# A change to a kernel

A Trainium2 kernel in raw Bass. Each change is traced through the code before it is run; then its result is given, and at the end why.

## The inputs

From the reference program:

~~~python
kernel_name = 'mk_conv_preact_d2_conv_nchw64_7ad1c0'
_drawn_inputs = setup_inputs
def setup_inputs(seed: int = 0):
    np.random.seed(seed)
    _w = jnp.asarray
    def _rec_inputs():
        import jax
        import jax.numpy as jnp
        _gk = jax.random.key(seed)
        x = -7.109e-05 + 0.9999 * jax.random.normal(jax.random.fold_in(_gk, 1), (16, 64, 256, 256), jnp.float32)
        return x
    x = _rec_inputs()
    def _L0_conv_setup():
        import jax, jax.numpy as jnp
        import numpy as np
        N_HEADS = 4
        key = jax.random.key(seed)
        k1, k2, k3 = jax.random.split(key, 3)
        x = jax.random.normal(k1, (16, 64, 256, 256), dtype=jnp.float32)
        weight_re = jax.random.normal(k2, (4, 16, 16, 32, 17), dtype=jnp.float32) * 0.01
        weight_im = jax.random.normal(k3, (4, 16, 16, 32, 17), dtype=jnp.float32) * 0.01
        bias = jnp.zeros((64, 1, 1), dtype=jnp.float32)
        return {'x': x, 'weight_re': weight_re, 'weight_im': weight_im, 'bias': bias}
    _L0_conv_all = _L0_conv_setup()
    _L0_conv_in = {k: v for k, v in _L0_conv_all.items() if k in ('weight_re', 'weight_im', 'bias', )}
    del _L0_conv_all
    def _L1_conv_setup():
        import jax, jax.numpy as jnp
        import numpy as np
        M_PER_GROUP = 16
        EPS = 0.001
        key = jax.random.key(seed)
        x = jax.random.normal(key, (32, 64, 64, 256), dtype=jnp.float32)
        return {'x': x}
    _L1_conv_all = _L1_conv_setup()
    _L1_conv_in = {k: v for k, v in _L1_conv_all.items() if k in ()}
    del _L1_conv_all
    return {
        "x": x,
        "L0_conv_weight_re": _L0_conv_in["weight_re"],
        "L0_conv_weight_im": _L0_conv_in["weight_im"],
        "L0_conv_bias": _L0_conv_in["bias"],
    }
def setup_inputs(seed=0):
    import zlib
    import numpy as np
    out = dict(_drawn_inputs(seed))
    spreads = {'L0_conv_bias': (0.0, 0.1)}
    factors = {'L0_conv_weight_re': 8.0, 'L0_conv_weight_im': 8.0}
    for name, (base, spread) in spreads.items():
        noise = np.random.default_rng([zlib.crc32(name.encode()), seed]).standard_normal(out[name].shape)
        drawn = base * np.exp(spread * noise) if base else spread * noise
        out[name] = jnp.asarray(drawn.astype(out[name].dtype))
    for name, factor in factors.items():
        out[name] = (out[name] * factor).astype(out[name].dtype)
    return out
~~~

## The kernel

This version passes the check below. Parts that the changes do not touch are left out, as marked.

~~~python
import concourse.bass as bass
from concourse import mybir
from contextlib import ExitStack
import numpy as np
P = 128
HEADS, HC = 4, 16
PAIRS = HC // 2
H = W = 256
KX, KY = 32, 17
KH, KW = 2 * KX, 2 * KY
KG, KA = 4, 8
AREA = H * W
GROUP = 2 * AREA
M = 16
BL = 32
# ... lines 16 to 22 stand in the diff
        out[name] = (at, at + n)
        at += n
    return out, at
def parts(a):
    out = []
    for _ in range(3):
        bits = a.astype(np.float32).view(np.uint32).astype(np.uint64)
        high = ((bits + 0x7FFF + ((bits >> 16) & 1)) & 0xFFFF0000).astype(np.uint32).view(np.float32)
        out.append(high)
        a = a.astype(np.float32) - high
    return out
def tables():
    where, n = columns()
    t = np.zeros((P, n), np.float64)
    def put(name, a, rows=slice(0, P)):
        t[rows, where[name][0]:where[name][1]] = a.reshape(a.shape[0], -1)
    th = 2 * np.pi / H
    hk = np.concatenate([np.cos(th * np.outer(np.arange(KX), np.arange(H))),
                         np.sin(th * np.outer(np.arange(KX), np.arange(H)))])
    wj = np.concatenate([np.cos(th * np.outer(np.arange(KY), np.arange(W))),
                         np.sin(th * np.outer(np.arange(KY), np.arange(W)))])
    cj = np.tile(np.where(np.arange(KY) == 0, 1.0, 2.0), 2) / AREA
    cj[KY] = 0.0
    par, chan, trig, i = np.unravel_index(np.arange(P), (2, 2, 2, NI))
    kx = 2 * i + par
    hk_row = hk[trig * KX + kx]
    put("hc", hk_row.reshape(2, 2, 2 * NI, H)[:, 0, :, 0:P].transpose(2, 0, 1))
    put("ew", wj.T.reshape(2, P, KW).transpose(1, 0, 2))
    hb = hk_row[:, None, :] * (chan[:, None] == np.arange(2))[:, :, None]
    put("hb", hb.reshape(P, 2 * H))
    put("e0", cj[:, None] * wj, slice(0, KW))
    put("e1", cj[:, None] * wj, slice(1, KW + 1))
    rot = np.zeros((P, P))
    for r in range(P):
        rot[r, r + NI if trig[r] == 0 else r - NI] = 1.0 if trig[r] == 0 else -1.0
    put("rot", rot)
    fold = np.zeros((P, KW + 1))
    fold[np.arange(KW + 1), np.arange(KW + 1)] = 1.0
    fold[KH + np.arange(KW + 1), np.arange(KW + 1)] = 1.0
    put("fold", fold)
    put("eye", np.eye(P))
    put("eye32", np.tile(np.eye(BL), (P // BL, 2)))
    dc = np.zeros((P, 1))
    dc[(kx == 0) & (trig == 0)] = 1.0
    put("dc", dc)
    norm = np.where(kx > 0, H / 2, np.where(trig == 0, H, 0))[:, None]
    put("hk", norm / (2 * H))
    put("hh", norm / 2)
    put("sgn", np.tile(np.repeat([-1.0, 1.0], HC), KG)[:, None])
# ... lines 72 to 78 stand in the diff
    put("mean", np.repeat(dc, P, 1) / GROUP)
    e = parts(cj[:, None] * wj)
    y = np.zeros((P, 2, W), np.float32)
    y[0:3 * KW, 0] = np.concatenate([e[0], e[0], e[0]])
    y[0:3 * KW, 1] = np.concatenate([e[1], e[2], e[1]])
    return np.concatenate([t.astype(np.float32), y.reshape(P, 2 * W)], 1)
class Chain:
    def __init__(self, eng, sem):
# ... lines 87 to 89 left out
    def __call__(self, ins):
        ins.then_inc(self.sem, 1)
# ... lines 92 to 98 left out
def whiten_kernel(nc, x, w_re, w_im, bias, table, out):
    f32, bf16 = mybir.dt.float32, mybir.dt.bfloat16
    ALU, ACT, AX = mybir.AluOpType, mybir.ActivationFunctionType, mybir.AxisListType
    B = x.shape[0]
    NU, NP = B * HEADS, B * HEADS * PAIRS
    ROWS = B * HEADS * HC * H
    DENOM = ROWS - 1.0
    where, ncols = columns()
    ds = bass.ds
    x_v = x.rearrange("b c (t p) w -> p (b c) t w", p=P)
    out_v = out.rearrange("b c (t p) w -> p (b c) t w", p=P)
    xh_d = nc.dram_tensor("xh_d", (NU, P, PAIRS, W), f32, kind="Internal").ap()
    gram_d = nc.dram_tensor("gram_d", (NU, P, PAIRS * 2 * BL), f32, kind="Internal").ap()
    spec_d = nc.dram_tensor("spec_d", (2, PAIRS, 2, NU, KX, KY), f32, kind="Internal").ap()
    conv_d = nc.dram_tensor("conv_d", (HEADS, B, 2, 2, KX, PAIRS, KY), f32, kind="Internal").ap()
    cov_d = nc.dram_tensor("cov_d", (P, 2, BL), f32, kind="Internal").ap()
    inv_d = nc.dram_tensor("inv_d", (2 * W // BL, M, M), f32, kind="Internal").ap()
    ctx = ExitStack()
    with ctx:
# ... lines 118 to 121 left out
        bank = [ctx.enter_context(nc.psum_tensor(f"bank{i}", [P, 512], f32)) for i in range(8)]
        tab = sb("tab", [P, ncols])
        reg1 = sb("reg1", [P, NP * KW])
        reg2 = sb("reg2", [P, max(NP * KW, 3 * 4352 + 2 * B * 136)])
        reg3 = sb("reg3", [P, max(NP * KY, 8192 + 512)])
        def T(name, rows=P):
            a, b = where[name]
            return tab[0:rows, a:b]
        def cut(reg, at, *shape):
            n = int(np.prod(shape))
            v = reg[:, at:at + n]
            if len(shape) > 1:
                names = [f"d{i}" for i in range(len(shape))]
                v = v.rearrange(f"p ({' '.join(names)}) -> p {' '.join(names)}",
                                **{k: s for k, s in zip(names[1:], shape[1:])})
            return v, at + n
# ... lines 138 to 151 stand in the diff
        cr, a = cut(reg3, a, 2, PAIRS, KH)
        x_re, _ = cut(reg3, 0, 16, 2, W)
        xh = sb("xh", [P, PAIRS, W])
        psu = sb("psu", [P, PAIRS, KY])
        xht = sb("xht", [P, 2, 2, P])
        gram = sb("gram", [P, PAIRS, 2 * BL])
        gmask = sb("gmask", [P, PAIRS, 2 * BL])
        ssq_part = sb("ssq_part", [P, NP])
        flat = lambda t: t.rearrange("p a b -> p (a b)")
        xh_f, xht_f, gmask_f = flat(xh[:, :, :]), xht[:, :, :, :].rearrange("p a b c -> p (a b c)"), flat(gmask[:, :, :])
        root_in, root_out = (xh_f[:, i * NP:i * NP + NP] for i in range(2))
        r0 = xh_f[:, 2 * 512:2 * 512 + NP]
        aug = xh_f[0:M, 3 * 512:4 * 512].rearrange("p (a b) -> p a b", a=M)
        step_ = xht_f[0:M, :].rearrange("p (a b) -> p a b", a=M)
        pick = gmask_f[:, 0:NP].rearrange("p (u n) -> p u n", n=PAIRS)
# ... lines 167 to 173 stand in the diff
        beta = sb("beta", [P, HEADS * PAIRS])
        qacc, a = cut(reg3, a, W + KW)
        gacc, a = cut(reg3, a, PAIRS * 2 * BL)
        R, a = cut(reg3, a, W)
        R = R[0:KW + 1]
        qt, qtp = sb("qt", [KW, KW + 1]), sb("qtp", [KW, P])
        cov, covg = sb("cov", [P, 2 * BL]), sb("covg", [P, 2 * BL])
        fac = sb("fac", [M, M])
        whit, msum, mwhit = sb("whit", [P, 2, P]), sb("msum", [P, 2, P]), sb("mwhit", [P, W])
        def half_words(a, n):
            return a.bitcast(bf16).rearrange("p (n w) -> p n w", n=n)
        o_sb, a = cut(reg1, 0, 4, 4, W) if NP >= 256 else cut(sb("o_buf", [P, 4096]), 0, 4, 4, W)
        big = reg1 if NP >= 256 else sb("p2_buf", [P, 7168])
        a = a if NP >= 256 else 0
        v_t, a = cut(big, a, 512)
# ... lines 189 to 192 left out
        ey = big[:, a + 1792:a + 2048].bitcast(bf16).rearrange("p (i w) -> p i w", i=2)
        a += 2048
        xt_sb, a = cut(big, a, 2, 2, 512)
        wr, a = cut(big, a, 2, 2, P)
        wp, a = cut(big, a, 2, 2, P)
        cs, a = cut(big, a, 4, 3, KW)
        names = """tab_in beta_in beta_zero
# ... lines 200 to 214 stand in the diff
                    vector=dict(v_split=2, xt_copied=2, d_copied=1, diag_done=1, rot_read=1, q_read=2, o_ready=4),
                    gpsimd=dict(gram_used=2, w_ready=2))
        START = {name: k for starts in HEAD.values() for name, k in starts.items()}
        S = {n: sem(n) for n in names}
        def nth(name, n):
            return S[name], START.get(name, 0) + n
        def head_start(eng, which):
            for name, k in HEAD[which].items():
                eng.sem_inc(S[name], k)
        block = ctx.enter_context(nc.Block())
        @block.sync
        def _(sp):
# ... lines 227 to 229 left out
            for c in range(2):
                sp.dma_start(beta[KX * c:KX * c + 1, :],
                             bias.rearrange("(n c) a b -> c (n a b)", c=2)[c:c + 1, :],
                             allow_slow_non_contiguous=True).then_inc(S["beta_in"], 16)
            def loads(u):
                for j in range(4):
                    sp.wait_ge(*nth(f"x_used{j}", u))
                    sp.dma_start(x_in[:, 4 * j:4 * j + 4], x_v[:, ds(u * HC + 4 * j, 4)]).then_inc(S[f"x_in{j}"], 16)
# ... lines 238 to 286 stand in the diff
            sp.dma_start(cov_d.rearrange("p a b -> p (a b)"), cov[:, :]).then_inc(S["cov_stored"], 16)
            sp.wait_ge(*nth("cov_stored", 16))
            for half in range(2):
                for s in range(2):
                    for q in range(4):
                        g = 8 * half + 4 * s + q
                        row = BL * q + M * s
                        sp.dma_start(aug[g:g + 1, :, 0:M],
                                     cov_d[row:row + M, half, M * s:M * s + M].unsqueeze(0)
# ... lines 296 to 300 left out
            for half in range(2):
                for s in range(2):
                    for q in range(4):
                        g = 8 * half + 4 * s + q
                        row = BL * q + M * s
                        sp.dma_start(whit[row:row + M, half, row:row + M], inv_d[g]).then_inc(S["whit_in"], 16)
            sp.wait_ge(*nth("ms_ready", 1))
            def load(t, j):
                sp.dma_start(x_re[:, 2 * j:2 * j + 2], x_v[:, ds(t * 8 + 2 * j, 2)]).then_inc(S[f"x_re_in{j}"], 16)
            def store(t, j):
                sp.wait_ge(*nth("o_ready", t * 8 + 2 * j + 2))
                sp.dma_start(out_v[:, ds(t * 8 + 2 * j, 2)],
# ... lines 313 to 325 left out
        def _(pe):
# ... lines 327 to 329 left out
            one = dict(start=True, stop=True)
            def products(u, q):
# ... lines 332 to 334 left out
                for half in range(2):
                    for c in range(2):
                        for t in range(2):
                            blk = x_in[:, 2 * q + c, t, P * half:P * half + P]
                            at = W * (q % 2) + P * half
                            ins = mm(bank[q // 2 % 2][:, at:at + P], blk, blk, start=c == 0 and t == 0 and half == 0,
                                     stop=c == 1 and t == 1, skip_group_check=True)
                if q % 2 == 1:
                    ins.then_inc(S["gram_mm"], 1)
# ... lines 344 to 346 left out
                for par in range(2):
                    for c in range(2):
                        row = KH * par + KX * c
                        ins = mm(bank[2 + q % 2][row:row + KX, 0:W], hc[:, par], halves[:, q % 2, par, c], **one)
                ins.then_inc(S["xh_mm"], 1)
            def transposes(u, q):
                pe.wait_ge(*nth("xt_copied", u * PAIRS + q - 1))
                pe.wait_ge(*nth("xh_copied", u * PAIRS + q + 1))
                for half in range(2):
                    ins = mm(bank[4 + q % 2][:, P * half:P * half + P], xh[:, q, P * half:P * half + P], T("eye"),
                             start=half == 0, stop=True, is_transpose=True, skip_group_check=True)
                ins.then_inc(S["xt_mm"], 1)
            def spectrum(u, q):
# ... lines 360 to 362 left out
                for half in range(2):
                    ins = mm(bank[6][:, KW * q:KW * q + KW], xht[:, q % 2, half], ew[:, half],
                             start=half == 0, stop=half == 1, skip_group_check=True)
                if q == PAIRS - 1:
                    ins.then_inc(S["d_mm"], 1)
                if q % 2 == 0:
                    ins.then_inc(S[f"x_used{q // 2}"], 1)
            def turned(u):
                pe.wait_ge(*nth("d_copied", u + 1))
                pe.wait_ge(*nth("rot_read", u))
                mm(bank[7][:, 0:PAIRS * KY].rearrange("p (n y) -> p n y", y=KY), T("rot"),
                   D[:, ds(u * PAIRS, PAIRS), KY:KW], **one).then_inc(S["rot_mm"], 1)
# ... lines 375 to 388 left out
            with pe.Fori(1, NU) as u:
                unit(u)
            transposes(NU - 1, PAIRS - 1)
            spectrum(NU - 1, PAIRS - 2)
            spectrum(NU - 1, PAIRS - 1)
            turned(NU - 1)
            pe.wait_ge(*nth("spectra_ready", 1))
            mm(bank[0][:, 0:NP], T("mean"), D[:, :, 0], **one).then_inc(S["stat_mm"], 1)
            mm(bank[1][:, 0:NP], T("ones"), ssq_part[:, :], **one).then_inc(S["stat_mm"], 1)
            for h in range(HEADS):
                pe.wait_ge(*nth("signed", h + 1))
                for a in range(KA):
                    for part, (y0, y1) in enumerate(((0, 9), (9, KY))):
                        n = h * 2 * KA + 2 * a + part
                        if n >= 2:
                            pe.wait_ge(*nth("mode_act", n - 1))
                            pe.wait_ge(*nth("mode_dve", n - 1))
                        for y in range(y0, y1):
                            for g in range(KG):
                                r = slice(32 * g, 32 * g + 32)
                                ins = mm(bank[2 * g + part][32 * g:32 * g + B, 32 * (y - y0):32 * (y - y0) + 32],
                                         modes_in[r, h % 2, :, KY * a + y],
                                         weights[r, h % 2, :, :, KY * a + y].rearrange("p r o -> p (r o)"), **one)
                        ins.then_inc(S["mode_mm"], 1)
            pe.wait_ge(*nth("conv_in", 16 * 8 * HEADS))
            with pe.Fori(0, NP // 32) as t:
                for e in range(2):
                    pe.wait_ge(*nth("rot2_act", t * 2))
                    mm(bank[2 + e][:, 0:16 * KY], T("rot"),
                       CTf[:, ds(t * 32 + 16 * e, 16)].rearrange("p n y -> p (n y)"), **one).then_inc(S["rot2_mm"], 1)
            pe.wait_ge(*nth("c_ready", 1))
            mm(bank[0][:, 0:NP], T("mean"), C[:, :, 0], **one).then_inc(S["m1_mm"], 1)
            pe.wait_ge(*nth("var_ready", 1))
# ... lines 422 to 434 stand in the diff
            pe.wait_ge(*nth("qt_ready", 1))
            mm(bank[1][0:KW + 1, 0:W], T("fold"), qacc[:, 0:W], start=True, stop=False)
            mm(bank[1][0:KW + 1, 0:W], qt[:, :], T("e0", KW), start=False, stop=True).then_inc(S["r_mm"], 1)
            pe.wait_ge(*nth("r_ready", 1))
            for half in range(2):
                for j in range(4):
                    w0 = P * half + BL * j
                    dst = bank[2][BL * j:BL * j + BL, BL * half:BL * half + BL]
                    e1 = T("e1", KW + 1)[:, w0:w0 + BL]
                    mm(dst, R[:, w0:w0 + BL], e1, start=half == 0, stop=False, skip_group_check=True)
                    mm(dst, e1, R[:, w0:w0 + BL], start=False, stop=False, skip_group_check=True)
                    ins = mm(dst, sneg[0:1, w0:w0 + BL], R[0:1, w0:w0 + BL], start=False, stop=True,
                             skip_group_check=True)
            ins.then_inc(S["cov_mm"], 1)
            for half in range(2):
                ins = mm(bank[3][:, P * half:P * half + P], R[0:1, P * half:P * half + P], T("ones", 1), start=half == 0,
                         stop=True, skip_group_check=True)
            ins.then_inc(S["ms_mm"], 1)
            pe.wait_ge(*nth("ms_ready", 1))
            pe.wait_ge(*nth("whit_in", 16 * 16))
            for half in range(2):
                ins = mm(bank[4][:, P * half:P * half + P], msum[:, half], whit[:, half], start=half == 0, stop=True,
                         skip_group_check=True)
            ins.then_inc(S["mw_mm"], 1)
            pe.wait_ge(*nth("mw_ready", 1))
            def expand(t, q):
                pe.wait_ge(*nth("cs_ready", t * 4 + q + 1))
                pe.wait_ge(*nth("v_split", t * 4 + q - 1))
                mm(bank[q % 2][0:3 * KW, :], cs[:, q].rearrange("p a b -> p (a b)"), T("hb"),
                   **one).then_inc(S["v_mm"], 1)
            def turn(t, q):
                pe.wait_ge(*nth(f"x_re_in{q}", t * 16 + 16))
                for half in range(2):
                    pe.wait_ge(*nth("xt2_copied", t * 8 + 2 * q + half - 1))
                    for c in range(2):
                        for r in range(2):
                            mm(bank[2 + half][:, H * c + P * r:H * c + P * r + P],
                               x_re[:, 2 * q + c, r, P * half:P * half + P], T("eye"), start=c == 0 and r == 0,
                               stop=False, is_transpose=True, skip_group_check=True)
                    pe.wait_ge(*nth("v_split", t * 4 + q + 1))
                    cols = slice(P * half, P * half + P)
                    mm(bank[2 + half][:, :], ey[0:3 * KW, 0, cols], v_1[0:3 * KW, q % 2],
                       start=False, stop=False, skip_group_check=True)
                    mm(bank[2 + half][:, :], ey[0:3 * KW, 1, cols], v_2[0:3 * KW, q % 2],
                       start=False, stop=True, skip_group_check=True).then_inc(S["xt2_mm"], 1)
            def whitened(t, q):
# ... lines 481 to 483 left out
                for c in range(2):
                    pe.wait_ge(*nth("o_ready", t * 8 + 2 * q + c - 3))
                    for r in range(2):
                        for half in range(2):
                            ins = mm(bank[4 + 2 * e + c][:, W * r + P * half:W * r + P * half + P],
                                     xt_sb[:, e, half, H * c + P * r:H * c + P * r + P], wp[:, e, half],
                                     start=r == 0 and half == 0, stop=True, skip_group_check=True)
                            if c == 0 and r == 0 and half == 0:
                                ins.then_inc(S[f"x_re_used{q}"], 1)
                    ins.then_inc(S["o_mm"], 1)
# ... lines 494 to 516 left out
        def _(act):
            head_start(act, "scalar")
            copy = lambda o, i, **k: nc.scalar.activation(o, i, ACT.Copy, **k)
            def spectra_out(u):
                act.wait_ge(*nth("rot_read", u + 1))
                for par in range(2):
                    for c in range(2):
                        for s in range(2):
                            row = KH * par + KX * c + NI * s
                            act.dma_start(spec_d[s, :, c, ds(u, 1), par:KX:2].rearrange("n u k y -> k (n u) y"),
                                          psu[row:row + NI]).then_inc(S["ps_stored"], 16)
            def unit(u, first=False):
                for q in range(PAIRS):
# ... lines 530 to 534 left out
                    copy(xh[:, q], bank[2 + q % 2][:, 0:W]).then_inc(S["xh_copied"], 1)
                    if q % 2 == 1:
# ... lines 537 to 541 left out
                        for i in range(4):
                            r = slice(BL * i, BL * i + BL)
                            ins = copy(gram[r, 2 * j:2 * j + 2].rearrange("p n (f b) -> p (n f) b", f=2),
                                       bank[j % 2][r, :].rearrange("p (n b) -> p n b", b=P)[:, :, BL * i:BL * i + BL])
                        ins.then_inc(S["gram_copied"], 1)
                    if q % 4 == 3:
                        j = q // 4
                        act.wait_ge(*nth("xh_copied", u * PAIRS + q + 1))
                        act.dma_start(xh_d[ds(u, 1), :, 4 * j:4 * j + 4].rearrange("u p a w -> (u p) a w"),
                                      xh[:, 4 * j:4 * j + 4]).then_inc(S[f"xh_out{j}"], 16)
                act.wait_ge(*nth("gram_copied", u * 4 + 4))
                act.dma_start(gram_d[ds(u, 1)].rearrange("u p a -> (u p) a"),
                              flat(gram[:, :, :])).then_inc(S["gram_out"], 16)
            unit(0, first=True)
            with act.Fori(1, NU) as u:
                unit(u)
# ... lines 558 to 566 stand in the diff
                            ins = copy(modes_out[32 * g:32 * g + B, :, a, :, y0:y1],
                                       bank[2 * g + part][32 * g:32 * g + B, 0:32 * (y1 - y0)].rearrange(
                                           "p (y r n) -> p r n y", r=4, n=PAIRS))
                        ins.then_inc(S["mode_act"], 1)
            with act.Fori(0, NP // 32) as t:
                for e in range(2):
                    act.wait_ge(*nth("rot2_mm", t * 2 + e + 1))
                    copy(C[:, ds(t * 32 + 16 * e, 16), KY:KW],
                         bank[2 + e][:, 0:16 * KY].rearrange("p (n y) -> p n y", y=KY),
                         scale=-1.0).then_inc(S["rot2_act"], 1)
# ... lines 577 to 580 left out
            copy(msum[:, :, :].rearrange("p a b -> p (a b)"), bank[3][:, 0:W]).then_inc(S["ms_ready"], 1)
            root(act, 3, root_in[0:M, 0:M])
            act.wait_ge(*nth("mw_mm", 1))
            copy(mwhit[:, :], bank[4][:, 0:W], scale=1.0 / ROWS).then_inc(S["mw_ready"], 1)
            def scaled(t, q):
                act.wait_ge(*nth("w_ready", t * 4 + q - 1))
                copy(wr[:, q % 2].rearrange("p a b -> p (a b)"), flat(whit[:, :, :]),
                     scale=r1[:, ds(t * 4 + q, 1)]).then_inc(S["w_scaled"], 1)
            def high(t, q):
                act.wait_ge(*nth("v_mm", t * 4 + q + 1))
# ... lines 591 to 595 left out
            def four(t, last=False):
                for q in range(4):
                    act.wait_ge(*nth("o_mm", t * 8 + 2 * q - 2))
                    for half in range(2):
                        act.wait_ge(*nth("xt2_mm", t * 8 + 2 * q + half + 1))
# ... lines 601 to 615 left out
        def _(pool):
# ... lines 617 to 619 left out
            pool.sem_inc(S["beta_zero"], 1)
            pch(nc.gpsimd.memset(whit[:, :, :], 0.0))
            pool.sem_inc(S["whit_zero"], 1)
            with pool.Fori(0, NU) as u:
                for q in range(PAIRS):
                    if q % 2 == 0:
                        pool.wait_ge(*nth(f"x_in{q // 2}", u * 16 + 16))
                    pool.wait_ge(*nth("xh_mm", u * PAIRS + q - 1))
# ... lines 628 to 633 stand in the diff
            with pool.Fori(0, NU // 2) as t:
                pch.enter(t, 4)
                for e in range(2):
                    pool.wait_ge(*nth(f"gram_in{e}", t * 16 + 16))
                    g3 = lambda a: a.rearrange("p (n b) -> p n b", b=2 * BL)
                    pch(nc.gpsimd.tensor_tensor(
                        out=g3(gram_w), in0=g3(gram_in[:, e]),
                        in1=r1sq[:, ds((t * 2 + e) * PAIRS, PAIRS)].unsqueeze(2).to_broadcast([P, PAIRS, 2 * BL]),
                        op=ALU.mult))
                    pch(nc.gpsimd.tensor_tensor(out=gacc, in0=gacc, in1=gram_w, op=ALU.add))
                    pool.sem_inc(S["gram_used"], 1)
            pch.leave(NU // 2)
# ... lines 646 to 648 left out
            def spectrum_of(t, q):
                pool.wait_ge(*nth("v_mm", t * 4 + q - 3))
                nc.gpsimd.tensor_copy(cs[:, q], C[:, ds(t * 4 + q, 1)].to_broadcast([P, 3, KW])
                                      ).then_inc(S["cs_ready"], 1)
            def four(t, last=False):
                for q in range(4):
# ... lines 655 to 658 left out
                    pool.wait_ge(*nth("o_mm", t * 8 + 2 * q - 2))
                    nc.gpsimd.tensor_tensor(out=wp[:, e], in0=wr[:, e],
                                            in1=T("eye").unsqueeze(1).to_broadcast([P, 2, P]),
                                            op=ALU.add).then_inc(S["w_ready"], 1)
# ... lines 663 to 668 left out
        def _(dve):
# ... lines 670 to 672 left out
            def inverse_root(n, r, a):
                dve.sem_inc(S["root_wanted"], 1)
# ... lines 675 to 682 left out
            def halves_sum(u, q):
# ... lines 684 to 686 left out
                v.tensor_tensor(out=halves[:, q % 2, 0], in0=x_in[:, 2 * q:2 * q + 2, 0],
                                in1=x_in[:, 2 * q:2 * q + 2, 1], op=ALU.add).then_inc(S["sum_made"], 1)
            def xt_copy(u, q):
                dve.wait_ge(*nth("xt_mm", u * PAIRS + q + 1))
                v.tensor_copy(xht[:, q % 2].rearrange("p a b -> p (a b)"),
                              bank[4 + q % 2][:, 0:W]).then_inc(S["xt_copied"], 1)
# ... lines 693 to 696 left out
            def diagonal(u):
# ... lines 698 to 700 left out
                dve.sem_inc(S["diag_done"], 1)
# ... lines 702 to 719 left out
            def turned(u):
                dve.wait_ge(*nth("rot_mm", u + 1))
                dve.wait_ge(*nth("ps_stored", 16 * 8 * u))
                v.tensor_tensor(out=psu[:, :, :], in0=bank[7][:, 0:PAIRS * KY].rearrange("p (n y) -> p n y", y=KY),
                                in1=D[:, ds(u * PAIRS, PAIRS), 0:KY], op=ALU.add).then_inc(S["rot_read"], 1)
            unit(0, first=True)
            with dve.Fori(1, NU) as u:
                ch.enter(u - 1, 2)
                unit(u)
            ch.leave(NU - 1)
            xt_copy(NU - 1, PAIRS - 1)
            diagonal(NU - 1)
            diagonal_sum(NU - 1)
            spectrum_kept(NU - 1)
            turned(NU - 1)
            dve.wait_ge(*nth("d_copied", NU))
            dve.sem_inc(S["spectra_ready"], 1)
            for n in ("xh_out0", "xh_out1", "gram_out"):
                dve.wait_ge(*nth(n, 16 * NU))
            dve.wait_ge(*nth("stat_mm", 2))
            ch(v.tensor_copy(m0[:, :], bank[0][:, 0:NP]))
            ch(v.tensor_copy(ssq[:, :], bank[1][:, 0:NP]))
            ch(v.tensor_tensor(out=tmp[:, :], in0=m0[:, :], in1=m0[:, :], op=ALU.mult))
            ch(v.scalar_tensor_tensor(out=r0[:, :], in0=ssq[:, :], scalar=1.0 / GROUP, in1=tmp[:, :],
                                      op0=ALU.mult, op1=ALU.subtract))
            ch(v.tensor_scalar(root_in[:, :], r0[:, :], EPS_GN, None, ALU.add))
            inverse_root(1, r0[:, :], root_in[:, :])
            for src, dst in ((m0[:, :], m0_row), (r0, r0_row)):
                ch(v.tensor_tensor(out=pick, in0=src.rearrange("p (u n) -> p u n", n=PAIRS),
                                   in1=T("pick").unsqueeze(1).to_broadcast([P, NU, PAIRS]), op=ALU.mult))
                ch(v.tensor_reduce(out=dst, in_=pick, axis=AX.X, op=ALU.add))
            ch(v.tensor_scalar(m0_row, m0_row, T("dcrow"), None, ALU.mult))
            def sign(h):
                dve.wait_ge(*nth(f"weights_in{h % 2}", (h // 2 + 1) * (16 * 32)))
                ch(v.tensor_scalar(weights[:, h % 2, 1], weights[:, h % 2, 1], T("sgn"), None, ALU.mult))
                dve.wait_ge(*nth(f"modes_in_in{h % 2}", (h // 2 + 1) * 16 * KG))
                mi = modes_in[:, h % 2]
                ch(v.tensor_tensor(out=mi[:, :, 0], in0=mi[:, :, 0], in1=m0_row[:, h:NU:HEADS], op=ALU.add))
                ch(v.tensor_tensor(out=mi, in0=mi, in1=r0_row[:, h:NU:HEADS].unsqueeze(2).to_broadcast(
                    [P, B, KA * KY]), op=ALU.mult))
# ... lines 760 to 768 stand in the diff
                        dve.wait_ge(*nth("mode_mm", h * 2 * KA + 2 * a + part + 1))
                        for g in range(2, 4):
                            ins = v.tensor_copy(modes_out[32 * g:32 * g + B, :, a, :, y0:y1],
                                                bank[2 * g + part][32 * g:32 * g + B, 0:32 * (y1 - y0)].rearrange(
# ... lines 773 to 779 stand in the diff
            ch(v.scalar_tensor_tensor(out=b0, in0=beta[:, :].unsqueeze(1).to_broadcast([P, B, HEADS * PAIRS]),
                                      scalar=float(AREA), in1=b0, op0=ALU.mult, op1=ALU.add))
            dve.wait_ge(*nth("rot2_act", NP // 16))
            dve.sem_inc(S["c_ready"], 1)
            dve.wait_ge(*nth("m1_mm", 1))
# ... lines 785 to 801 stand in the diff
            ch(v.memset(qacc, 0.0))
            ch(v.memset(cr.rearrange("p a b c -> p (a b c)"), 0.0))
            dve.sem_inc(S["r1_ready"], 1)
            with dve.Fori(0, NU // 2) as t:
                ch.enter(t, 8)
                for e in range(2):
                    n = ds((t * 2 + e) * PAIRS, PAIRS)
                    dve.wait_ge(*nth("q_mm", t * 2 + e - 1))
                    ch(v.tensor_scalar(crs[:, e, :, W:W + KW], C[:, n], T("hh"), None, ALU.mult))
                    ch(v.tensor_tensor(out=cr[:, e, :, 1:KW + 1], in0=C[:, n],
                                       in1=r1sq[:, n].unsqueeze(2).to_broadcast([P, PAIRS, KW]), op=ALU.mult))
                    ch(v.tensor_scalar(cr[:, e, :, 0], r1[:, n], T("dc"), None, ALU.mult))
                    dve.sem_inc(S["cr_ready"], 1)
                for e in range(2):
                    dve.wait_ge(*nth("q_mm", t * 2 + e + 1))
                    ch(v.tensor_tensor(out=qacc, in0=bank[2 + e][:, 0:W + KW], in1=qacc, op=ALU.add))
                    dve.sem_inc(S["q_read"], 1)
            ch.leave(NU // 2)
            dve.sem_inc(S["qacc_ready"], 1)
            dve.wait_ge(*nth("act_chain", 1))
            ch(v.tensor_tensor(out=qt[:, :], in0=qtp[:, 0:KW + 1], in1=qtp[:, KH:KH + KW + 1], op=ALU.add))
            ch(v.tensor_scalar(qt[:, 0:1], qt[:, 0:1], 2.0, None, ALU.mult))
            dve.sem_inc(S["qt_ready"], 1)
            dve.wait_ge(*nth("r_mm", 1))
            ch(v.tensor_copy(R[:, :], bank[1][0:KW + 1, 0:W]))
            ch(v.tensor_scalar(sneg[:, :], R[0:1, :], -1.0 / ROWS, None, ALU.mult))
            dve.sem_inc(S["r_ready"], 1)
            dve.wait_ge(*nth("gram_used", NU))
            ch(v.tensor_reduce(out=covg[:, :], in_=gacc.rearrange("p (n b) -> p b n", b=2 * BL), axis=AX.X,
                               op=ALU.add))
            dve.wait_ge(*nth("cov_mm", 1))
            ch(v.tensor_tensor(out=cov[:, :], in0=bank[2][:, 0:2 * BL], in1=covg[:, :], op=ALU.add))
            ch(v.tensor_scalar(cov[:, :], cov[:, :], (1.0 - EPS_W) / DENOM / DENOM, None, ALU.mult))
            ch(v.scalar_tensor_tensor(out=cov[:, :], in0=T("eye32"), scalar=EPS_W / DENOM, in1=cov[:, :],
                                      op0=ALU.mult, op1=ALU.add))
            dve.sem_inc(S["cov_ready"], 1)
# ... lines 838 to 841 left out
            for j in range(M - 1):
                n = M - 1 - j
                ch(v.reciprocal(fac[:, 0:1], aug[:, j, j:j + 1]))
                ch(v.tensor_scalar(fac[:, 1:1 + n], aug[:, j + 1:M, j], fac[:, 0:1], None, ALU.mult))
# ... lines 846 to 852 left out
            dve.sem_inc(S["inv_ready"], 1)
            dve.wait_ge(*nth("mw_ready", 1))
            def split(t, q):
# ... lines 856 to 859 left out
                v.scalar_tensor_tensor(out=v_t[r], in0=v_h[r, e], scalar=T("cut1", 3 * KW), in1=bank[e][r, :],
                                       op0=ALU.mult, op1=ALU.add).then_inc(S["v_rest"], 1)
                dve.wait_ge(*nth("xt2_mm", 2 * n - 2))
# ... lines 863 to 865 left out
                v.scalar_tensor_tensor(out=v_1[r, e], in0=v_m[r, 0], scalar=T("cut2", 3 * KW), in1=v_t[r],
                                       op0=ALU.mult, op1=ALU.add).then_inc(S["v_split"], 1)
            def result(t, q):
                dve.wait_ge(*nth(f"out_stored{q}", t * 16))
                for c in range(2):
                    dve.wait_ge(*nth("o_mm", t * 8 + 2 * q + c + 1))
                    v.scalar_tensor_tensor(
# ... lines 873 to 876 left out
                        op0=ALU.add, op1=ALU.subtract).then_inc(S["o_ready"], 1)
# ... lines 878 to 910 left out
~~~

## The check

Each version is built for the chip and then run in the instruction-level simulator with its race detector on. The run must end, and the outputs must be finite and agree with the reference within bounds. A version can fail by a data race, a semaphore race, a deadlock, NaN or inf, wrong values, a read of memory that it has not written, or a refusal by the build. The simulator fills memory that was never written with NaN and refuses most reads of bytes that still belong to an earlier tile.

## Change 1, to the kernel above

~~~diff
--- before.py
+++ after.py
@@ -16,7 +16,7 @@
 EPS_GN, EPS_W = 1e-5, 1e-3
 NI = KX // 2
 COLS = dict(cut1=1, cut2=1, hc=KH, ew=2 * KW, hb=2 * H, e0=W, e1=W, rot=P, fold=KW + 1, eye=P, eye32=2 * BL, dc=1, hk=1, hh=1,
-            sgn=1, dcrow=1, pick=PAIRS, weigh=KW, ones=P, mean=P)
+            sgn=1, dcrow=1, pick=PAIRS, ones=P, mean=P)
 def columns():
     at, out = 0, {}
     for name, n in COLS.items():
@@ -72,7 +72,6 @@
     rows = np.arange(P)
     put("dcrow", np.where(rows < HC, -float(AREA), 0.0)[:, None])
     put("pick", (rows[:, None] // 2 % PAIRS == np.arange(PAIRS)).astype(float))
-    put("weigh", np.tile(2 * cj, (P, 1)))
     put("ones", np.ones((P, P)))
     put("cut1", np.repeat([0.0, -1.0, -1.0], KW)[:, None], slice(0, 3 * KW))
     put("cut2", np.repeat([0.0, 0.0, -1.0], KW)[:, None], slice(0, 3 * KW))
@@ -138,14 +137,16 @@
         hc = T("hc").rearrange("p (a k) -> p a k", a=2)
         ew = T("ew").rearrange("p (t j) -> p t j", t=2)
         D, _ = cut(reg1, 0, NP, KW)
-        halves, _ = cut(reg2, 0, 2, 2, 2, W)
         C, _ = cut(reg2, 0, NP, KW)
         weights, a = cut(reg2, 0, 2, 2, HC, KA * KY)
         modes_in, a = cut(reg2, a, 2, B, KA * KY)
+        halves, _ = cut(reg2, a, 2, 2, 2, W)
         modes_out, a = cut(reg2, a, 4, KA, PAIRS, KY)
         x_in, _ = cut(reg3, 0, 16, 2, W)
         CTf, _ = cut(reg3, 0, NP, KY)
         CT = CTf.rearrange("p (b h c) k -> p b h c k", h=HEADS, c=PAIRS)
+        VN = min(64, NP // 2)
+        work, _ = cut(reg3, 0, 2, VN, KW)
         crs, a = cut(reg3, 0, 2, PAIRS, W + KW)
         gram_in, a = cut(reg3, a, 2, PAIRS * 2 * BL)
         gram_w, a = cut(reg3, a, PAIRS * 2 * BL)
@@ -167,7 +168,6 @@
         m0_row, r0_row = xht_f[:, 0:NU], xht_f[:, NU:2 * NU]
         ey_f = xh_f[:, 2 * 512:3 * 512]
         sneg = xht_f[0:1, 0:W]
-        work = gmask_f[:, 0:15 * KW].rearrange("p (a b) -> p a b", b=KW)
         inv = gmask_f[0:M, 0:M * M].rearrange("p (a b) -> p a b", a=M)
         m0, ssq, tmp = sb("m0", [P, NP]), sb("ssq", [P, NP]), sb("tmp", [P, NP])
         m1, r1, r1sq = m0, ssq, ssq_part
@@ -200,15 +200,15 @@
             x_in0 x_in1 x_in2 x_in3 x_used0 x_used1 x_used2 x_used3 gram_mm gram_copied sum_made diff_made xh_mm xh_copied xt_mm xt_copied d_mm d_copied
             xh_out0 xh_out1 gram_out diag_done dve_chain act_chain pool_chain pe_chain
             spectra_ready stat_mm rot_mm rot_read root_wanted root_done ps_ready ps_stored
-            modes_in_in0 modes_in_in1 weights_in0 weights_in1 signed mode_mm mode_act mode_dve conv_stored conv_in
-            rot2_mm rot2_act c_ready m1_mm var_ready var_mm r1_ready
-            crs_in0 crs_in1 gram_in0 gram_in1 cr_ready q_mm q_read gram_used
+            modes_in_in0 modes_in_in1 weights_in0 weights_in1 signed mode_mm mode_act mode_dve conv_stored0 conv_stored1 conv_in
+            rot2_mm rot2_act c_ready m1_mm var_base var_prod var_ready var_mm r1_ready
+            crs_in00 crs_in01 crs_in10 crs_in11 gram_in0 gram_in1 cr_ready q_half q_mm q_read gram_used
             qacc_ready qt_mm qt_ready r_mm r_ready cov_mm cov_ready cov_stored aug_in inv_ready inv_stored whit_zero whit_in
             ms_mm ms_ready mw_mm mw_ready
             cs_ready w_scaled w_ready x_re_in0 x_re_in1 x_re_in2 x_re_in3 v_mm ey_in ey_ready v_high v_rest v_mid v_split xt2_mm xt2_copied o_mm o_ready x_re_used0 x_re_used1 x_re_used2 x_re_used3
             out_stored0 out_stored1 out_stored2 out_stored3""".split()
         HEAD = dict(sync={},
-                    tensor=dict(x_used0=1, x_used1=1, x_used2=1, x_used3=1, q_mm=2, v_mm=4, xt2_mm=4, o_mm=4,
+                    tensor=dict(x_used0=1, x_used1=1, x_used2=1, x_used3=1, q_half=2, q_mm=2, v_mm=4, xt2_mm=4, o_mm=4,
                                 x_re_used0=1, x_re_used1=1, x_re_used2=1, x_re_used3=1, xh_mm=2),
                     scalar=dict(ps_stored=1, xh_copied=2, gram_copied=2, rot2_act=1, xt2_copied=2, xh_out0=1,
                                 xh_out1=1, gram_out=1, out_stored0=1, out_stored1=1, out_stored2=1, out_stored3=1),
@@ -238,49 +238,65 @@
             loads(0)
             with sp.Fori(1, NU) as u:
                 loads(u)
+            def weights_load(h):
+                for g in range(KG):
+                    for s in range(2):
+                        for r in range(2):
+                            row = 32 * g + HC * s
+                            src = (w_re, w_im)[(s + r) % 2][h, :, :, KA * g:KA * g + KA, 0:KY].rearrange(
+                                "i (n c) k y -> c i n (k y)", c=2)
+                            for c in range(2):
+                                sp.dma_start(weights[row:row + HC, h % 2, r, PAIRS * c:PAIRS * c + PAIRS],
+                                             src[c]).then_inc(S[f"weights_in{h % 2}"], 16)
+            def modes_load(h):
+                for g in range(KG):
+                    sp.dma_start(modes_in[32 * g:32 * g + 32, h % 2],
+                                 spec_d[:, :, :, h:NU:HEADS, KA * g:KA * g + KA].rearrange(
+                                     "s n c b k y -> (s n c) b (k y)")).then_inc(S[f"modes_in_in{h % 2}"], 16)
+            def conv_store(h, part):
+                sp.wait_ge(*nth("mode_act", h * 2 * KA + KA * (part + 1)))
+                sp.wait_ge(*nth("mode_dve", h * 2 * KA + KA * (part + 1)))
+                for g in range(KG):
+                    for r in range(2):
+                        kx = KA * g + KA // 2 * part
+                        sp.dma_start(conv_d[h, :, :, r, kx:kx + KA // 2].rearrange("b c k n y -> b c (k n y)"),
+                                     modes_out[32 * g:32 * g + B, 2 * r:2 * r + 2,
+                                               KA // 2 * part:KA // 2 * part + KA // 2].rearrange(
+                                         "p c k n y -> p c (k n y)")).then_inc(S[f"conv_stored{part}"], 16)
+            weights_load(0)
+            weights_load(1)
+            sp.wait_ge(*nth("ps_stored", 16 * 8 * NU))
+            modes_load(0)
+            modes_load(1)
             for n in ("xh_out0", "xh_out1", "gram_out"):
                 sp.wait_ge(*nth(n, 16 * NU))
-            sp.wait_ge(*nth("ps_stored", 16 * 8 * NU))
-            for h in range(HEADS + 1):
-                if h < HEADS:
-                    if h >= 2:
-                        sp.wait_ge(*nth("mode_mm", (h - 1) * 2 * KA))
-                    for g in range(KG):
-                        sp.dma_start(modes_in[32 * g:32 * g + 32, h % 2],
-                                     spec_d[:, :, :, h:NU:HEADS, KA * g:KA * g + KA].rearrange(
-                                         "s n c b k y -> (s n c) b (k y)")).then_inc(S[f"modes_in_in{h % 2}"], 16)
-                        for s in range(2):
-                            for r in range(2):
-                                row = 32 * g + HC * s
-                                src = (w_re, w_im)[(s + r) % 2][h, :, :, KA * g:KA * g + KA, 0:KY].rearrange(
-                                    "i (n c) k y -> c i n (k y)", c=2)
-                                for c in range(2):
-                                    sp.dma_start(weights[row:row + HC, h % 2, r, PAIRS * c:PAIRS * c + PAIRS],
-                                                 src[c]).then_inc(S[f"weights_in{h % 2}"], 16)
-                if h >= 1:
-                    sp.wait_ge(*nth("mode_act", h * 2 * KA))
-                    sp.wait_ge(*nth("mode_dve", h * 2 * KA))
-                    for g in range(KG):
+            for h in range(HEADS):
+                if 1 <= h < HEADS - 1:
+                    sp.wait_ge(*nth("mode_mm", h * 2 * KA))
+                    weights_load(h + 1)
+                    modes_load(h + 1)
+                for part in range(2):
+                    conv_store(h, part)
+                for part in range(2):
+                    sp.wait_ge(*nth(f"conv_stored{part}", (h + 1) * (16 * 2 * KG)))
+                for par in range(2):
+                    for c in range(2):
                         for r in range(2):
-                            sp.dma_start(conv_d[h - 1, :, :, r, KA * g:KA * g + KA].rearrange("b c k n y -> b c (k n y)"),
-                                         modes_out[32 * g:32 * g + B, 2 * r:2 * r + 2].rearrange(
-                                             "p c k n y -> p c (k n y)")).then_inc(S["conv_stored"], 16)
-                    sp.wait_ge(*nth("conv_stored", h * (16 * 2 * KG)))
-                    for par in range(2):
-                        for c in range(2):
-                            for r in range(2):
-                                row = KH * par + KX * c + NI * r
-                                sp.dma_start(CT[row:row + NI, :, h - 1].rearrange("p b c k -> p b (c k)"),
-                                             conv_d[h - 1, :, c, r, par:KX:2].rearrange("b k n y -> k b (n y)")
-                                             ).then_inc(S["conv_in"], 16)
+                            row = KH * par + KX * c + NI * r
+                            sp.dma_start(CT[row:row + NI, :, h].rearrange("p b c k -> p b (c k)"),
+                                         conv_d[h, :, c, r, par:KX:2].rearrange("b k n y -> k b (n y)")
+                                         ).then_inc(S["conv_in"], 16)
             sp.wait_ge(*nth("c_ready", 1))
             sp.dma_start(ey_f, table[:, ncols:ncols + 2 * W]).then_inc(S["ey_in"], 16)
             with sp.Fori(0, NU // 2) as t:
                 for e in range(2):
-                    sp.wait_ge(*nth("q_mm", t * 2 + e - 1))
+                    for part in range(2):
+                        sp.wait_ge(*nth(("q_half", "q_mm")[part], t * 2 + e - 1))
+                        n = slice(4 * part, 4 * part + 4)
+                        sp.dma_start(crs[:, e, n, 0:W],
+                                     xh_d[ds(t * 2 + e, 1), :, n].rearrange("u p a w -> (u p) a w")
+                                     ).then_inc(S[f"crs_in{e}{part}"], 16)
                     sp.wait_ge(*nth("gram_used", t * 2 + e - 1))
-                    sp.dma_start(crs[:, e, :, 0:W], xh_d[ds(t * 2 + e, 1)].rearrange("u p a w -> (u p) a w")
-                                 ).then_inc(S[f"crs_in{e}"], 16)
                     sp.dma_start(gram_in[:, e], gram_d[ds(t * 2 + e, 1)].rearrange("u p a -> (u p) a")
                                  ).then_inc(S[f"gram_in{e}"], 16)
             sp.wait_ge(*nth("cov_ready", 1))
@@ -422,13 +438,16 @@
             mm(bank[1][:, 0:NP], T("ones"), tmp[:, :], **one).then_inc(S["var_mm"], 1)
             with pe.Fori(0, NU // 2) as t:
                 for e in range(2):
-                    pe.wait_ge(*nth(f"crs_in{e}", t * 16 + 16))
                     pe.wait_ge(*nth("cr_ready", t * 2 + e + 1))
                     pe.wait_ge(*nth("q_read", t * 2 + e - 1))
                     for q in range(PAIRS):
+                        if q % 4 == 0:
+                            pe.wait_ge(*nth(f"crs_in{e}{q // 4}", t * 16 + 16))
                         c = q % 2
                         ins = mm(bank[2 + e][KH * c:KH * c + KH, 0:W + KW], cr[:, e, q], crs[:, e, q],
                                  start=q < 2, stop=q >= PAIRS - 2)
+                        if q == 3:
+                            ins.then_inc(S["q_half"], 1)
                     ins.then_inc(S["q_mm"], 1)
             pe.wait_ge(*nth("qacc_ready", 1))
             nc.tensor.transpose(bank[0][0:KW, 0:P], qacc[:, W:W + KW], T("eye")).then_inc(S["qt_mm"], 1)
@@ -558,9 +577,9 @@
             spectra_out(NU - 1)
             root(act, 1, root_in[:, :])
             for h in range(HEADS):
-                if h >= 1:
-                    act.wait_ge(*nth("conv_stored", h * (16 * 2 * KG)))
                 for a in range(KA):
+                    if h >= 1 and a % 4 == 0:
+                        act.wait_ge(*nth(f"conv_stored{a // 4}", h * (16 * 2 * KG)))
                     for part, (y0, y1) in enumerate(((0, 9), (9, KY))):
                         act.wait_ge(*nth("mode_mm", h * 2 * KA + 2 * a + part + 1))
                         for g in range(2):
@@ -628,6 +647,10 @@
                     nc.gpsimd.tensor_tensor(out=halves[:, q % 2, 1], in0=x_in[:, 2 * q:2 * q + 2, 0],
                                             in1=x_in[:, 2 * q:2 * q + 2, 1],
                                             op=ALU.subtract).then_inc(S["diff_made"], 1)
+            for i in range(NP // VN):
+                pool.wait_ge(*nth("var_base", i + 1))
+                nc.gpsimd.tensor_tensor(out=work[:, i % 2], in0=work[:, i % 2], in1=C[:, VN * i:VN * i + VN],
+                                        op=ALU.mult).then_inc(S["var_prod"], 1)
             pool.wait_ge(*nth("r1_ready", 1))
             pch(nc.gpsimd.memset(gacc, 0.0))
             pch.enter(None, 0)
@@ -760,9 +783,9 @@
                 dve.sem_inc(S["signed"], 1)
             sign(0)
             for h in range(HEADS):
-                if h >= 1:
-                    dve.wait_ge(*nth("conv_stored", h * (16 * 2 * KG)))
                 for a in range(KA):
+                    if h >= 1 and a % 4 == 0:
+                        dve.wait_ge(*nth(f"conv_stored{a // 4}", h * (16 * 2 * KG)))
                     if a == 4 and h + 1 < HEADS:
                         sign(h + 1)
                     for part, (y0, y1) in enumerate(((0, 9), (9, KY))):
@@ -773,7 +796,8 @@
                                                     "p (y r n) -> p r n y", r=4, n=PAIRS))
                         ins.then_inc(S["mode_dve"], 1)
             dve.wait_ge(*nth("conv_in", 16 * 8 * HEADS))
-            dve.wait_ge(*nth("conv_stored", HEADS * 16 * 2 * KG))
+            for part in range(2):
+                dve.wait_ge(*nth(f"conv_stored{part}", HEADS * 16 * 2 * KG))
             ch(v.tensor_copy(C[:, :, 0:KY], CTf))
             dve.wait_ge(*nth("beta_in", 32))
             b0 = C[:, :, 0].rearrange("p (b n) -> p b n", n=HEADS * PAIRS)
@@ -785,17 +809,24 @@
             ch(v.tensor_tensor(out=m1[:, :], in0=bank[0][:, 0:NP], in1=m0[:, :], op=ALU.add))
             ch(v.tensor_scalar(tmp[:, :], m1[:, :], T("dc"), -float(AREA), ALU.mult, ALU.mult))
             ch(v.tensor_tensor(out=C[:, :, 0], in0=C[:, :, 0], in1=tmp[:, :], op=ALU.add))
-            for n in range(0, NP, 15):
-                s = slice(n, min(n + 15, NP))
-                k = s.stop - s.start
-                wk = work[:, 0:k]
-                ch(v.scalar_tensor_tensor(out=wk, in0=C[:, s], scalar=T("hk"), in1=D[:, s], op0=ALU.mult, op1=ALU.add))
-                ch(v.tensor_tensor(out=wk, in0=wk, in1=C[:, s], op=ALU.mult))
-                ch(v.tensor_tensor(out=wk, in0=wk, in1=T("weigh").unsqueeze(1).to_broadcast([P, k, KW]), op=ALU.mult))
-                ch(v.tensor_reduce(out=tmp[:, s], in_=wk, axis=AX.X, op=ALU.add))
+            ch(v.memset(C[:, :, KY], 0.0))
+            def var_sum(i):
+                dve.wait_ge(*nth("var_prod", i + 1))
+                ch(v.tensor_reduce(out=tmp[:, VN * i:VN * i + VN], in_=work[:, i % 2], axis=AX.X, op=ALU.add))
+                ch(v.scalar_tensor_tensor(out=tmp[:, VN * i:VN * i + VN], in0=work[:, i % 2, :, 0], scalar=-0.5,
+                                          in1=tmp[:, VN * i:VN * i + VN], op0=ALU.mult, op1=ALU.add))
+            for i in range(NP // VN):
+                s = slice(VN * i, VN * i + VN)
+                ch(v.scalar_tensor_tensor(out=work[:, i % 2], in0=C[:, s], scalar=T("hk"), in1=D[:, s],
+                                          op0=ALU.mult, op1=ALU.add))
+                dve.sem_inc(S["var_base"], 1)
+                if i >= 1:
+                    var_sum(i - 1)
+            var_sum(NP // VN - 1)
             dve.sem_inc(S["var_ready"], 1)
             dve.wait_ge(*nth("var_mm", 1))
-            ch(v.tensor_tensor(out=r1[:, :], in0=bank[1][:, 0:NP], in1=ssq[:, :], op=ALU.add))
+            ch(v.scalar_tensor_tensor(out=r1[:, :], in0=bank[1][:, 0:NP], scalar=4.0 / AREA, in1=ssq[:, :],
+                                      op0=ALU.mult, op1=ALU.add))
             ch(v.tensor_scalar(root_in[:, :], r1[:, :], 1.0 / GROUP, EPS_GN, ALU.mult, ALU.add))
             inverse_root(2, r1[:, :], root_in[:, :])
             ch(v.tensor_tensor(out=r1sq[:, :], in0=r1[:, :], in1=r1[:, :], op=ALU.mult))
~~~

### Trace

1. The diff in order.
 - `COLS` and `tables`: `weigh` goes.
 - Buffers: `halves` moves in `reg2` to after `modes_in`; `VN` is added, and `work` moves from `gmask_f` to `cut(reg3, 0, 2, VN, KW)`.
 - Semaphores: `conv_stored` splits in two and `crs_in` in four; `var_base`, `var_prod` and `q_half` are new, `q_half` with a head start of 2.
 - Sync: weights and modes are preloaded, conv stores run in two parts, and crs loads run in two parts.
 - Tensor: the `crs_in` waits move into the q loop, and `q_half` is raised at q == 3.
 - Scalar and Vector: conv waits are made at a = 0 and a = 4.
 - GpSimd: the variance product is new.
 - Vector: the variance loop, a memset of `C[:, :, KY]`, and the 4/AREA factor on r1.

2. Sizes: B = 16, so NU = 64 and NP = 512. In `reg2`, `weights` is 2·2·16·136 = 8704 words at 0..8704, and `modes_in` is 2·16·136 = 4352 at 8704..13056. `halves` is 2048 at 13056..15104, and `modes_out` is 4352 at 13056..17408. `reg2` has 17408 words, so all fit.

3. Does the early weights load hit `halves`? Not any more: the two ranges are disjoint, as are `modes_in` and `halves`. `modes_out` does alias `halves`, but its writers wait on `mode_mm`, which the tensor queue raises after all its `xh_mm` reads. The Trainium skill (TensorE page) says matmuls complete in program order. Closed.

4. Preload counts. `weights_load` issues 4·2·2·2 = 32 DMAs, 512 per head, which matches `(h // 2 + 1) * (16 * 32)`. `modes_load` issues 4 DMAs, 64 per head, which matches `16 * KG`. `spec_d` is read after `ps_stored` 16·8·NU. At h = 1 the sync queue waits for `mode_mm` 16 and loads head 2 into slot 0, whose head 0 matmuls are done. At h = 2 it waits for 32 and loads head 3 into slot 1. `if 1 <= h < HEADS - 1` stops there, so heads 0..3 are each loaded once.

5. Can the head loop deadlock? `sign(1)` runs in head 0 at a = 4, and its data is preloaded. `sign(2)` runs in head 1 at a = 4, and its load needs only `mode_mm` 16 and comes before `conv_store(1, 0)`. `sign(3)` follows the same pattern. In head 1, Scalar and Vector wait at a = 0 for `conv_stored0` ≥ 128. That comes from 8 DMAs issued after `mode_act` and `mode_dve` reach 8, which head 0 gives at a = 3. At a = 4 they wait for `conv_stored1` ≥ 128, issued at count 16. No cycle.

6. Conv store indices. Part 0 covers a = 0..3 and rows kx = 8g..8g+3; part 1 covers a = 4..7 and kx = 8g+4..8g+7. Source and destination are both c × (4·8·17). The sync queue waits for both parts before it issues the CT loads and before the next head's stores, so no later increment can stand in for an earlier one.

7. Variance values. The old weight was 2·cj: 2/AREA at column 0, 4/AREA elsewhere and 0 at KY. The new sum takes −0.5 of column 0, zeroes `C[:, :, KY]` so that product is 0, and scales by 4/AREA later. Column 0 gets 0.5·4/AREA = 2/AREA. The values agree.

8. Variance hand-off. VN = 64 gives 8 passes. Pass 0 writes slot 0 and raises `var_base` to 1, and GpSimd multiplies in place and raises `var_prod`. Pass 1 writes slot 1, then `var_sum(0)` waits for `var_prod` 1. Pass 2 rewrites slot 0 only after `var_sum(0)` has read it. After pass 7 comes `var_sum(7)`. The operands are fp32 in SBUF, which GpSimd may use. Within these two engines the slots are ordered.

9. Who else owns the bytes of `work`? It occupies `reg3` words 0..4352: slot 0 is 0..2176 and slot 1 is 2176..4352. `CTf` at 0..8704 was copied to `C`, and its rot2 readers are done by the wait `rot2_act` NP // 16 before `c_ready`. That side closes.

10. Another tenant is `crs, a = cut(reg3, 0, 2, PAIRS, W + KW)`: 2·8·290 = 4640 words, also from 0. Slot 0 is 0..2320 and slot 1 is 2320..4640. Does anything hold the crs loads until the variance is over? The sync queue runs `sp.wait_ge(*nth("c_ready", 1))`, issues the `ey_f` DMA with no wait after it, and enters the Fori.

11. First trip, t = 0. For e = 0 the wait on `q_half` is 2 + 0 − 1 = 1, and on `q_mm` it is also 1; the head starts are 2 each, so both pass at once. For e = 1 both waits are for 2 and pass too. `gram_used` starts at 2 and passes as well. So all four crs loads may be issued right after `c_ready`.

12. What runs on Vector after `c_ready`? It waits for `m1_mm`, does m1, tmp, the update of `C[:, :, 0]` and the memset, then writes `work[:, 0]` at `reg3` 0..2176 with the scalar_tensor_tensor. GpSimd rewrites it and Vector reduces it, for 8 passes. The DMA for e = 0, part 0 writes `crs[:, 0, 0:4, 0:W]`, words 0..255, 290..545 and so on, over the same bytes. No later semaphore is awaited by the sync queue before it: neither `var_ready` nor `r1_ready` appears there. In the other direction, Vector does not wait on any `crs_in` before using `work`. Nothing orders the two, so both the write against write and the GpSimd and Vector reads are exposed. In the base, `work` lay in `gmask_f`, so the early crs prefetch was harmless there.

13. Could the wait for `m1_mm`, which `mm(bank[0]...)` raises, order them? It orders Tensor with Vector only; the DMA queue is not in it. The suspicion stands.

14. Remaining places. `q_half` is raised at q = 3 after the matmuls that read `crs` 0..3, so reload of part 0 at the next trip is ordered; part 1 waits for `q_mm`. For t = 0 each crs half counts 16, matching `t * 16 + 16`. The visible semaphore names come to roughly 111, under the 256 on the core, of which some are reserved.

15. Forecast: the build should go through and no cycle is seen. The crs prefetch into `reg3` is unordered with the variance's `work` on every schedule, and wrong numbers could only follow from that. The race detector should report it first.

Verdict before the run: it fails with a data race (chance of passing: 4 in 100).

### Result

The version failed with a data race.

~~~text
RaceCondition: Single-core race (core 0)
WRITE(reg3) without proper synchronization with prior op WRITE(reg3) that updates crs_in00 to 16, but this WRITE only waited on crs_in00 >= 0. The prior op is SDMA packets on HWDGE queue of SP (qSPDynamicHW) engines 0,1,2,3,4,5,6,7,8,9,10,11,12,13,14,15 (#500 on engine 0).
Prior Instruction I-391 :  SP DMACopy out=[dt.float32@reg3_set:[[8704, 128], [290, 4], [1, 256]], R64[SP_bcreg0_lo:SP_bcreg0_hi]] in=[dt.float32@xh_d_set:R[SP_tmp_389][[2048, 128], [256, 4], [1, 256]], R64[SP_bcreg0_lo:SP_bcreg0_hi]] queue=qSPDynamicHW mode=Copy oob_is_err=True cce_op=AluOpType.bypass single_packet=False ant_dge_precooked=True  update:S[crs_in00]+=16
Current Instruction I-5194 : DVE TensorScalarPtr wait:S[dve_chain]>=161 out=[dt.float32@reg3_set:[[8704, 128], [1, 2176]]] in=[dt.float32@reg2_set:[[17408, 128], [1, 2176]], dt.float32@tab_set+1514:[[1782, 128], [1, 1]], dt.float32@reg1_set:[[17408, 128], [1, 2176]]] op0=AluOpType.mult reverse0=False op1=AluOpType.add reverse1=False apply_transpose=False is_tensor_scalar_addr=False is_scalar_tensor_tensor=True is_tensor_tensor_scan=False negate_second_output=False  update:S[dve_chain]++1
~~~

## Trying a fix

Step 12 found this fault. The `crs_in00` DMA (I-391) writes rows [290, 4], [1, 256] from word 0 of `reg3`; I-5194 writes `work[:, 0]`, words 0..2175, having waited on no `crs_in00` count. The new placement of `work` requires crs loads to follow `var_ready`.

~~~diff
--- before.py
+++ after.py
@@ -289,4 +289,5 @@
             sp.wait_ge(*nth("c_ready", 1))
             sp.dma_start(ey_f, table[:, ncols:ncols + 2 * W]).then_inc(S["ey_in"], 16)
+            sp.wait_ge(*nth("var_ready", 1))
             with sp.Fori(0, NU // 2) as t:
                 for e in range(2):
~~~

`var_ready` follows `var_sum(7)`, and each `var_sum` first waits for `var_prod`, so both engines' uses of `work` precede all crs loads. No step up to `var_ready` needs a DMA behind the new wait, so no cycle forms, and the count 1 has no head start. The remaining risk is a fault in the split crs loop that the first race hid; its printed counts close. Chance of passing: 90 in 100.

The patched version passed the check.

The pass confirms that the race is gone and that no second fault shows in the check; the patched version was not run on a chip. The patch cures the fault by adding the missing order. It gives up the overlap of the first `crs` loads with the variance. The first `gram_in` loads wait too, though they start at word 4640, past the end of `work`, and need no such order.

## Why change 1 failed

The deciding rule comes from the message: a DMA's write and an engine's write to the same bytes need proper synchronization, such as a semaphore wait, that orders one after the other. Before the change `work` lay in `gmask_f`, which shares no bytes with `crs`, so the same early prefetch met nothing. The Trainium skill (the architecture page) calls unsynced concurrent access to the same memory a real hazard, so it stands on a chip too: the trip 0 `crs` data or the variance could be overwritten. Not run.

The trace in hindsight. The forecast was right, and steps 10 to 12 decided it.

Step 5 has one false clause. It says the load for `sign(2)` "needs only `mode_mm` 16". In the sync queue it also stands behind `conv_store(0, 0)` and `conv_store(0, 1)`, which wait for `mode_act` and `mode_dve` at 8 and 16, and behind `conv_stored0` and `conv_stored1` at 128. Head 0 supplies all of these, so its finding of no cycle stands, and the patched version bears it out.

Step 8 relies on `Chain`, whose body is partly left out. So does the patch: `var_ready` is raised by `dve.sem_inc`, and that the last reads of `work` are complete by then rests on the waits of `Chain`.

To carry over. When a scratch buffer moves into a region shared by phases, list every access that other phases make to that region, and for each DMA in a loop compute its first-trip waits with the head starts included. A prefetch that was harmless before may then be ordered with nothing.
